# A change to a kernel

A Trainium2 kernel in raw Bass. Each change is traced through the code before it is run; then its result is given, and at the end why.

## The inputs

From the reference program:

~~~python
kernel_name = 'mk_gnn_ffn_d1_gnn_r8_351ed9'
~~~

The reference program's inputs, by name, type and shape:

~~~text
x: float32 [6250, 256]
src: int32 [206250]
dst: int32 [206250]
L0_gnn_W: float32 [4, 256, 64]
L0_gnn_a_src: float32 [4, 64]
L0_gnn_a_dst: float32 [4, 64]
L0_ffn_gate_w: float32 [256, 16]
L0_ffn_gate_b: float32 [16]
L0_ffn_w1: float32 [16, 256, 512]
L0_ffn_b1: float32 [16, 512]
L0_ffn_w2: float32 [16, 512, 256]
L0_ffn_b2: float32 [16, 256]
L0_ffn_gamma: float32 [256]
L0_ffn_beta: float32 [256]
~~~

## The kernel

This version passes the check below. Parts that the changes do not touch are left out, as marked.

~~~python
from contextlib import ExitStack
import concourse.bass as bass
from concourse import mybir
F32 = mybir.dt.float32
I32 = mybir.dt.int32
BF16 = mybir.dt.bfloat16
ALU = mybir.AluOpType
ACT = mybir.ActivationFunctionType
AX = mybir.AxisListType
P = 128
G = 4
RING = 8
# ... lines 13 to 20 left out
BATCH = 3
TINY = 1e-30
RMAX = bass.bass_isa.ReduceOp.max
# ... lines 24 to 29 stand in the diff
    counted = rounds is None
    if counted:
        rounds = (count - head - tail) // unroll
    def peeled(i):
        for stage, lag in stages:
            if 0 <= i - lag and (not counted or i - lag < count):
                stage(i - lag, (i - lag) % unroll, (i - lag) // unroll)
    for i in range(head):
        peeled(i)
    with eng.Fori(0, rounds) as r:
        for u in range(unroll):
            for stage, lag in stages:
                at = head + u - lag
                stage(r * unroll + at, at % unroll, r + at // unroll)
    if counted:
        for i in range(head + rounds * unroll, count + last):
            peeled(i)
        return
    for i in range(last):
        for stage, lag in stages:
# ... lines 50 to 55 stand in the diff
    N, D = out.shape
    HEADS, DH = a_src.shape
    EXPERTS, _, F = w1.shape
    TOP = 2
    NT = -(-N // P)
    REST = N - (NT - 1) * P
    KD = D // P
    FC = F // P
    ROW = D + HEADS
# ... lines 65 to 70 stand in the diff
    FULL_CHUNKS = E // P
    KEPT = NT - 1 - 32
    DR, HEAD = 4, 12
    MOST = (N * TOP + EXPERTS * (P - 1)) // P
    TILES = HEAD + -(-(MOST - HEAD) // DR) * DR
    assert N * TOP // P > HEAD
# ... lines 77 to 81 left out
    def sem(name):
        return nc.alloc_semaphore(name=name)
# ... lines 84 to 89 left out
    with whole:
# ... lines 91 to 102 left out
        iota_f = sb(attention, "iota_f", [P, 512])
# ... lines 104 to 112 left out
        visit_base = sb(graph, "visit_base", [P, VISITS])
        visit_tile = sb(graph, "visit_tile", [1, VISITS], I32)
        visit_group = sb(graph, "visit_group", [1, VISITS], I32)
        visit_word = sb(graph, "visit_word", [1, VISITS], I32)
# ... lines 117 to 119 left out
        BULK = 6
        def bulk_rstd(step, stats, at, ready):
# ... lines 122 to 127 left out
            nc.vector.scalar_tensor_tensor(out=a, in0=b, scalar=1.0 / D, in1=a, op0=ALU.mult, op1=ALU.add).then_inc(ready, 1)
        def stepper(eng, semaphore, base=0):
            count = [0]
            def step(instruction):
                count[0] += 1
                instruction.then_inc(semaphore, 1)
                eng.wait_ge(semaphore, base + count[0])
            return step
        apart = sem("apart")
# ... lines 137 to 139 left out
        PART = (NT - 1) // XC
# ... lines 141 to 155 left out
        with ExitStack() as ctx:
# ... lines 157 to 183 left out
            def _(sp):
# ... lines 185 to 227 left out
            def _(act):
# ... lines 229 to 236 left out
                def root(part, at):
                    act.wait_ge(a_var, part + 1)
                    nc.scalar.activation(rstd[:, at], ln_tmp[:, 0, at], ACT.Sqrt, bias=eps_col[:, 0:1]).then_inc(a_root, 1)
# ... lines 240 to 256 left out
            def _(pool):
# ... lines 258 to 260 left out
                nc.gpsimd.iota(iota_i[:, :], [[1, 512]], base=0, channel_multiplier=0).then_inc(a_const, 1)
                nc.gpsimd.iota(iota_pi[:, :], [[1, 1]], base=0, channel_multiplier=1).then_inc(a_const, 1)
                pool.wait_ge(a_identz, 1)
                nc.gpsimd.affine_select(out=ident[:, :], in_=ident[:, :], compare_op=ALU.not_equal, fill=1.0,
                                        base=0, pattern=[[-1, P]], channel_multiplier=1).then_inc(a_const, 1)
                def arrive(part):
                    pool.wait_ge(a_x[part], 16)
                    pool.sem_inc(a_arrived, 1)
                def arrive_turned(pieces):
                    for i in pieces:
                        pool.wait_ge(a_xT[i], 16)
                        pool.sem_inc(a_turned, 1)
# ... lines 273 to 289 left out
            def _(dve):
# ... lines 291 to 296 left out
                for k in range(2):
                    nc.vector.tensor_tensor(wprod[:, k, :, :], wcat[:, :, 0:D], over(rows_bc[:, k * D:(k + 1) * D].unsqueeze(1), [P, KD, D]),
                                            ALU.mult).then_inc(a_wprod, 1)
# ... lines 300 to 303 left out
                def centre(c):
                    dve.wait_ge(a_sums, 1)
                    nc.vector.scalar_tensor_tensor(out=centred[:, c, :], in0=psW[:, 0:D + 2 * HEADS], scalar=-1.0 / D, in1=wcat[:, c, :],
                                                   op0=ALU.mult, op1=ALU.add).then_inc(a_centred, 1)
# ... lines 308 to 325 left out
                def next_part(t, s, r):
# ... lines 327 to 347 left out
                def find_spread(i, lo, hi):
# ... lines 349 to 351 left out
                    nc.vector.tensor_scalar(spread[:, i, HEADS:SH], spread[:, i, SH:SH + HEADS], -1.0, None, ALU.mult).then_inc(a_spread, 1)
                def aside(t, s, r):
# ... lines 354 to 362 left out
                    if t == TABLES + 3:
# ... lines 364 to 367 left out
                        nc.vector.tensor_scalar(below[:, 0, 0:VISITS], iota_f[:, 0:VISITS], thr[:, 2:3], None, ALU.is_ge).then_inc(a_ge, 1)
                        nc.vector.tensor_scalar(below[:, 1, 0:GROUPS], iota_f[:, 0:GROUPS], thr[:, 1:2], None, ALU.is_gt).then_inc(a_ge, 1)
                    if t == TABLES + 6:
                        dve.wait_ge(a_cnt, 2)
                        step(nc.vector.tensor_scalar(visit_base[:, :], psA[1][:, 0:VISITS], -float(P), None, ALU.mult))
                        step(nc.vector.tensor_copy(visit_tile[:, :], psA[1][0:1, 0:VISITS]))
                        step(nc.vector.scalar_tensor_tensor(out=visit_group[:, :], in0=psA[1][0:1, 0:VISITS], scalar=-1.0,
                                                            in1=iota_f[0:1, 0:VISITS], op0=ALU.mult, op1=ALU.add))
                        step(nc.vector.tensor_scalar(visit_slot[:, :], visit_group[:, :], RING - 1, None, ALU.bitwise_and))
# ... lines 377 to 382 stand in the diff
                    if t == EARLY + 5:
                        dve.wait_ge(a_edges[0], 16)
                        step(nc.vector.tensor_scalar(dst_mod[:, :], dst_raw[:, :], P - 1, None, ALU.bitwise_and))
                        nc.vector.tensor_copy(dst_mod_h[:, :], dst_mod[:, :]).then_inc(a_mod, 1)
                pipeline(dve, NT, PART, PART, [(next_part, 0), (aside, 0), (copy_es, 3)], tail=PART + 1)
# ... lines 388 to 394 left out
                nc.vector.tensor_scalar(npass_i[:, :], npass_f[:, 1:2], float(PASSES_MAX), None, ALU.min).then_inc(a_passes, 1)
# ... lines 396 to 399 left out
            def _(pe):
# ... lines 401 to 405 left out
                def aside(t, s, r):
# ... lines 407 to 411 left out
                    if t == TABLES + 4:
                        pe.wait_ge(a_ge, 2)
                        nc.tensor.matmul(psA[1][:, 0:VISITS], ones[0:NT, :], below[0:NT, 0, 0:VISITS], start=True, stop=True).then_inc(a_cnt, 1)
                        nc.tensor.matmul(psA[2][:, 0:GROUPS], ones[0:NT, :], below[0:NT, 1, 0:GROUPS], start=True, stop=True).then_inc(a_cnt, 1)
# ... lines 416 to 430 left out
        nc.all_engine_barrier()
        b_vstep = sem("b_vstep")
        b_pstep = sem("b_pstep"); b_nodes = sem("b_nodes")
# ... lines 434 to 440 stand in the diff
        b_fstep = sem("b_fstep"); b_rden = sem("b_rden"); b_scaled = sem("b_scaled"); b_added = sem("b_added")
        b_stats = sem("b_stats"); b_var = sem("b_var")
        SETTLED = 3 * PART
# ... lines 444 to 449 stand in the diff
            decided = sb(ctx, "decided", [P, NT, HEADS])
            pass_tmp = sb(ctx, "pass_tmp", [P, NT, HEADS])
            passes_left = sb(ctx, "passes_left", [P, 32])
            rden_b = pass_tmp
            stats_b = decided[:, :, :].rearrange("p t h -> p (t h)")[:, 0:PART * 6].rearrange("p (t c) -> p t c", c=6)
            ring = sb(ctx, "ring", [P, RING, G, ROW])
            es_edge = sb(ctx, "es_edge", [P, 4, G, HEADS])
            S = xs[:, KEPT:KEPT + 2 * SR, :].rearrange("p (s o) c -> p s (o c)", o=2).rearrange("p s (g e) -> p s g e", g=G)
            ST = xs[:, KEPT + 2 * SR:KEPT + 4 * SR, :].rearrange("p (s o) c -> p s (o c)", o=2)
            dst_bc = sb(ctx, "dst_bc", [P, RING, G * P], BF16)
            earg = sb(ctx, "earg", [P, 4, 3, G * HEADS])
            msg = sb(ctx, "msg", [P, SR, G, ROW])
            psE = [ps(ctx, f"psEb{i}") for i in range(SR // 2)]
            psM = [ps(ctx, f"psMb{i}") for i in range(2)]
            psP = [ps(ctx, f"psPb{i}") for i in range(2)]
            def dest_of(s):
                return psE[s // 2][:, (s % 2) * G * SH:(s % 2 + 1) * G * SH]
            block = ctx.enter_context(nc.Block())
            @block.sync
            def _(sp):
                npass = sp.value_load(npass_i[0:1, 0:1], min_val=1, max_val=PASSES_MAX)
                with sp.Fori(0, npass) as k:
                    def uses(s):
                        return len(range(s, GROUPS, RING))
                    def relay(g, s, r):
                        sp.wait_ge(b_landed[s], 16 * G * (k * uses(s) + r + 1))
                        sp.nop().then_inc(b_group, 1)
                    def load_pair(g, at):
                        sp.dma_start(dst_bc[:, 2 * at:2 * at + 2, :].rearrange("p o f -> p (o f)"),
# ... lines 479 to 516 stand in the diff
                            nc.gpsimd.indirect_dma_start(ring[:, s, c, :], None, z_table,
# ... lines 518 to 538 stand in the diff
                                                      over(level[:, :].unsqueeze(1), [P, NT, HEADS]), ALU.add))
                    pass_step(nc.vector.scalar_tensor_tensor(out=pass_tmp[:, :, :], in0=pass_tmp[:, :, :], scalar=SLOPE,
                                                             in1=pass_tmp[:, :, :], op0=ALU.mult, op1=ALU.max))
                    pass_step(nc.vector.scalar_tensor_tensor(out=nodes[:, :, HEADS:SH], in0=decided[:, :, :], scalar=FAR,
                                                             in1=pass_tmp[:, :, :], op0=ALU.mult, op1=ALU.add))
# ... lines 544 to 546 left out
                    pass_step(nc.vector.tensor_scalar(passes_left[:, 2:3], passes_left[:, 1:2], -1.0, 1.0, ALU.mult, ALU.add))
                    for h in range(HEADS):
                        nc.vector.tensor_tensor(acc[:, :, h * DH:(h + 1) * DH], acc[:, :, h * DH:(h + 1) * DH],
# ... lines 550 to 601 stand in the diff
                            nc.vector.tensor_scalar(at, at, passes_left[:, 1:2], passes_left[:, 2:3], ALU.mult, ALU.add).then_inc(b_rden, 1)
# ... lines 603 to 669 stand in the diff
                    def weight(v, s, r):
                        n = v - CLOSED - 1 if isinstance(v, int) else -1
# ... lines 672 to 711 stand in the diff
        c_root = sem("c_root"); c_gate = sem("c_gate"); c_xn = sem("c_xn"); c_xT_ps = sem("c_xT_ps")
        c_xT = sem("c_xT"); c_log_ps = sem("c_log_ps"); c_log = sem("c_log"); c_gap = sem("c_gap")
        c_exp = sem("c_exp"); c_strict = sem("c_strict"); c_taken = sem("c_taken"); c_rank = sem("c_rank")
        c_b1 = sem("c_b1"); c_b1_ps = sem("c_b1_ps"); c_iota = sem("c_iota");
        c_valid = sem("c_valid"); c_saved = [sem(f"c_saved{i}") for i in range(4)]
        c_slot = sem("c_slot"); c_low = sem("c_low"); c_eq = sem("c_eq"); c_by_tile = sem("c_by_tile")
        c_x = [sem(f"c_x{i}") for i in range(3)]
        c_past = sem("c_past"); c_past_ps = sem("c_past_ps")
        c_by_part = sem("c_by_part"); c_listed = sem("c_listed")
        with ExitStack() as ctx:
# ... lines 722 to 734 left out
            total = sb(ctx, "total", [P, EXPERTS, NT])
            upto = sb(ctx, "upto", [P, EXPERTS, NT])
            resets = sb(ctx, "resets", [P, EXPERTS, NT])
            reverse_i = sb(ctx, "reverse_i", [P, EXPERTS], I32)
            reverse = sb(ctx, "reverse", [P, EXPERTS])
# ... lines 740 to 745 left out
            iota_h = sb(ctx, "iota_h", [P, P], BF16)
            tile_h = sb(ctx, "tile_h", [P, NT], BF16)
# ... lines 748 to 763 left out
            def _(sp):
                for i, lo in enumerate((KEPT, 2 * PART, 3 * PART)):
                    hi = (i + 2) * PART
                    sp.dma_start(xs[:, lo:hi, :], x[:, lo:hi, :]).then_inc(c_x[i], 16)
# ... lines 768 to 777 left out
            def _(pool):
                nc.gpsimd.iota(reverse_i[:, :], [[-1, EXPERTS]], base=EXPERTS, channel_multiplier=0).then_inc(c_iota, 1)
                nc.gpsimd.memset(valid[:, :], 1.0).then_inc(c_valid, 1)
                pool.wait_ge(c_valid, 1)
                nc.gpsimd.affine_select(out=valid[:, NT - 1:NT], in_=valid[:, NT - 1:NT], compare_op=ALU.is_ge, fill=0.0,
                                        base=REST - 1, pattern=[[0, 1]], channel_multiplier=-1).then_inc(c_iota, 1)
                nc.gpsimd.affine_select(out=strict[:, :], in_=ones[:, :], compare_op=ALU.is_gt, fill=0.0,
                                        base=0, pattern=[[1, P]], channel_multiplier=-1).then_inc(c_strict, 1)
                for landed in c_x:
                    pool.wait_ge(landed, 16)
                    pool.sem_inc(c_arrived, 1)
                for n, (k, lo, hi) in enumerate(LISTS):
# ... lines 790 to 792 left out
                    nc.gpsimd.tensor_tensor(high[:, n % LR, 0:hi - lo, 0, :], high[:, n % LR, 0:hi - lo, 2, :],
                                            over(tile_h[:, lo:hi].unsqueeze(2), [P, hi - lo, TILES]), ALU.mult).then_inc(c_by_tile, 1)
            @block.scalar
            def _(act):
                def root(part, at):
                    if not (isinstance(part, int) and part == 0):
                        act.wait_ge(c_var, part)
                    nc.scalar.activation(rstd[:, at], ln_tmp[:, 0, at], ACT.Sqrt, bias=eps_col[:, 0:1]).then_inc(c_root, 1)
# ... lines 801 to 810 left out
                def weight(t, s, r):
# ... lines 812 to 830 left out
            def _(pe):
# ... lines 832 to 859 left out
                for n, (k, lo, hi) in enumerate(LISTS):
# ... lines 861 to 869 left out
                    rounds = (hi - lo - 2) // 4
# ... lines 871 to 877 left out
            def _(dve):
                step = stepper(dve, c_vstep)
                late = slice(SETTLED, NT)
# ... lines 881 to 883 left out
                def tile_stats(t):
                    nc.vector.bn_stats(stats[:, bass.ds(t, 1), :].rearrange("p o s -> p (o s)"),
                                       xs[:, bass.ds(t, 1), :].rearrange("p o c -> p (o c)")).then_inc(c_stats, 1)
# ... lines 887 to 899 stand in the diff
                    return n, slice(XC * PART, NT) if n == 1 else bass.ds((r + 1) * PART, PART)
                def add_sums(t, s, r):
                    static = isinstance(r, int)
                    if static and r >= XC or s % 2 or s >= 8:
                        return
                    n, _ = part_of(r)
                    if s == 0 and not (static and r == 0):
# ... lines 907 to 913 stand in the diff
                        return
                    at = bass.ds((r + 1) * PART + s // 2 * BATCH, BATCH)
                    nc.vector.tensor_tensor(xs[:, at, :], xs[:, at, :], acc[:, at, 0:D], ALU.add).then_inc(c_added, 1)
                def next_part(t, s, r):
                    static = isinstance(r, int)
# ... lines 919 to 921 left out
                    if s % 2 and s < 8 and (n == PART or s == 1):
                        dve.wait_ge(c_added, r * (PART // BATCH) + s // 2 + 1)
                        for u in range(s // 2 * BATCH, min(s // 2 * BATCH + BATCH, n)):
# ... lines 925 to 931 left out
                def norm(t, s, r):
                    if not early(t, 4):
                        dve.wait_ge(c_xT_ps, t - 3)
                        dve.wait_ge(c_saved[s % 4], 16 * (r * (PART // 4) + s // 4))
                    nc.vector.tensor_scalar(xn[:, s % 4, :], xs[:, bass.ds(t, 1), :].rearrange("p o c -> p (o c)"),
                                            mean[:, bass.ds(t, 1)], rstd[:, bass.ds(t, 1)],
                                            ALU.subtract, ALU.mult).then_inc(c_xn, 1)
                def keep_logit(t, s, r):
# ... lines 940 to 946 stand in the diff
                for k in range(TOP):
                    step(nc.vector.tensor_reduce(top[:, k, :], logits[:, :, :], AX.X, ALU.max))
                    step(nc.vector.tensor_tensor(work[:, :, :], logits[:, :, :], over(top[:, k, :].unsqueeze(2), wide), ALU.is_equal))
                    step(nc.vector.tensor_tensor(work[:, :, :], work[:, :, :], rev, ALU.mult))
                    step(nc.vector.tensor_reduce(best[:, :], work[:, :, :], AX.X, ALU.max))
                    step(nc.vector.tensor_tensor(hot[:, k, :, :], rev, over(best[:, :].unsqueeze(2), wide), ALU.is_equal))
                    if k < TOP - 1:
                        step(nc.vector.scalar_tensor_tensor(out=logits[:, :, :], in0=hot[:, k, :, :], scalar=-FAR,
                                                            in1=logits[:, :, :], op0=ALU.mult, op1=ALU.add))
                nc.vector.tensor_tensor(gap[:, 0, :], top[:, 1, :], top[:, 0, :], ALU.subtract).then_inc(c_gap, 1)
                step(nc.vector.tensor_tensor(taken[:, :, :], hot[:, 0, :, :], hot[:, 1, :, :], ALU.add))
                nc.vector.tensor_tensor(taken[:, :, :], taken[:, :, :], over(valid[:, :].unsqueeze(2), wide), ALU.mult).then_inc(c_taken, 1)
# ... lines 959 to 987 left out
                nc.vector.tensor_scalar(past[:, :], iota_f[0:EXPERTS, 0:TILES], own_end[:, 0:1], None, ALU.is_ge).then_inc(c_past, 1)
# ... lines 989 to 1036 left out
        with ExitStack() as ctx:
# ... lines 1038 to 1050 left out
            def _(sp):
# ... lines 1052 to 1060 left out
            def _(pool):
                def fetch(j, s, r):
# ... lines 1063 to 1065 left out
                    pool.sem_inc(apart, 1)
                    nc.gpsimd.indirect_dma_start(rows_sb[:, s, :], None, norm_rows,
                                                 bass.IndirectOffsetOnAxis(ap=src_sb[:, s, :], axis=0)).then_inc(d_rows[s], 16)
                def put(j, s, r):
                    pool.wait_ge(d_y, j + 1)
                    pool.wait_ge(d_dst, j + 1)
                    pool.sem_inc(apart, 1)
                    nc.gpsimd.indirect_dma_start(pair_rows, bass.IndirectOffsetOnAxis(ap=dst_sb[:, s, :], axis=0),
                                                 y_sb[:, s, :], None).then_inc(d_stored[s], 16)
                rounds = load_rounds(pool)
                pipeline(pool, None, DR, HEAD, [(fetch, 0), (put, DR + 2)], rounds=rounds)
                for s in range(DR):
                    pool.wait_ge(d_stored[s], rounds * 16 + 16 * (HEAD // DR))
                pool.sem_inc(d_done, 1)
            @block.tensor
            def _(pe):
# ... lines 1082 to 1109 left out
            def _(act):
# ... lines 1111 to 1120 left out
                def relu(j, s, r):
# ... lines 1122 to 1125 left out
                    for f in range(FC):
                        last = nc.scalar.activation(hid[:, s % 2, f, :], psH[s % 2][:, f * P:(f + 1) * P], ACT.Relu,
                                                    bias=b1T[:, bass.ds(e, 1), f:f + 1].rearrange("p o f -> p (o f)"))
# ... lines 1129 to 1131 left out
            def _(dve):
# ... lines 1133 to 1164 left out
        with ExitStack() as ctx:
# ... lines 1166 to 1171 left out
            def _(act):
                def root(t, s, r):
                    act.wait_ge(e_var, t + 1)
                    nc.scalar.activation(mv[:, s, 8:9], mv[:, s, 7:8], ACT.Sqrt, bias=eps_col[:, 0:1]).then_inc(e_root, 1)
# ... lines 1176 to 1185 left out
            def _(pe):
# ... lines 1187 to 1199 left out
            def _(dve):
# ... lines 1201 to 1203 left out
                def variance(t, s, r):
                    dve.wait_ge(e_sum, t + 1)
                    dve.sem_inc(apart, 1)
# ... lines 1207 to 1210 left out
                def scale(t, s, r):
                    if not early(t, ER):
                        dve.wait_ge(e_out[s], 16 * r)
                    nc.vector.scalar_tensor_tensor(out=y[:, s, :], in0=psS[s % DG][:, 0:D], scalar=mv[:, s, 6:7], in1=affine[:, 0:D],
                                                   op0=ALU.subtract, op1=ALU.mult).then_inc(e_fin, 1)
# ... lines 1216 to 1218 left out
            def _(pool):
                def spread_second(t, s, r):
                    if not early(t, DG):
                        pool.wait_ge(e_ps, t - DG + 1)
                    nc.gpsimd.tensor_tensor(diag[:, s % DG, 1, :], ident[:, :], over(share[:, 1, bass.ds(t, 1)], [P, P]), ALU.mult).then_inc(e_diag2, 1)
# ... lines 1224 to 1229 left out
            def _(sp):
# ... lines 1231 to 1252 left out
def kernel(**inputs):
# ... lines 1254 to 1280 left out
    for name, a in laid.items():
        a = _np.ascontiguousarray(a)
        arrays[f"in_{name}_dram"] = a
        args.append(nc.dram_tensor(f"in_{name}_dram", a.shape, _mybir.dt.from_np(a.dtype), kind="ExternalInput").ap())
# ... lines 1285 to 1288 left out
~~~

## The check

Each version is built for the chip and then run in the instruction-level simulator with its race detector on. The run must end, and the outputs must be finite and agree with the reference within bounds. A version can fail by a data race, a semaphore race, a deadlock, NaN or inf, wrong values, a read of memory that it has not written, or a refusal by the build. The simulator fills memory that was never written with NaN and refuses most reads of bytes that still belong to an earlier tile. The race detector takes semaphore waits and drains, with what follows from them, as order. Queue order serves between TensorE's matmuls and transposes, except in the row-tile case below; on another engine it does not order a compute instruction's write after an earlier compute instruction's read, whatever the distance. It also counts as data races, when nothing orders them, two engines on one PSUM bank and 32-partition quadrant, reads included; two matmuls from different row tiles of one tiling mode into one bank and quadrant; and two Pool instructions in which different Q7 cores both read or both write the same 16 partitions, the cores being counted from each operand's start partition. A wait on an engine's compute instruction covers its earlier compute instructions. Most reads of SBUF or PSUM bytes last written under another tensor's name are refused, padding included.

## Change 1, to the kernel above

~~~diff
--- before.py
+++ after.py
@@ -24,6 +24,7 @@
 PAD_DST = 1 << 20
 AHEAD = 6
 ZR = 12
+SOON = AHEAD + 1
 def pipeline(eng, count, unroll, head, stages, tail=0, rounds=None):
     last = max(lag for _, lag in stages)
     head = -(-head // unroll) * unroll
@@ -50,6 +51,12 @@
             if i < lag:
                 at = head + i - lag
                 stage(rounds * unroll + at, at % unroll, rounds + at // unroll)
+def written_out(count, unroll, stages):
+    for i in range(count + max(lag for _, lag in stages)):
+        for stage, lag in stages:
+            v = i - lag
+            if 0 <= v < count:
+                stage(v, v % unroll, v // unroll)
 def early(item, depth):
     return isinstance(item, int) and item < depth
 def gnn_moe_kernel(nc, E, x, x_turned, src_cols, dst_cols, dst_flat, dst_last, W, a_src, a_dst, gate_w, gate_b, w1, b1, w2, b2, gamma, beta, out):
@@ -65,6 +72,8 @@
     CHUNKS = -(-E // P)
     GROUPS = -(-CHUNKS // G)
     assert GROUPS * G * P > E
+    TILE_SPAN = 1 << (NT - 1).bit_length()
+    assert GROUPS * RING * TILE_SPAN < 1 << 24
     FULL = E // (G * P)
     VISITS = FULL + NT
     BLOCKS = -(-CHUNKS // P)
@@ -377,6 +386,8 @@
                         step(nc.vector.tensor_copy(visit_word[:, :], visit_slot[:, :]))
                         step(nc.vector.scalar_tensor_tensor(out=visit_word[:, MSG_TO_ACC:VISITS], in0=visit_tile[:, 0:VISITS - MSG_TO_ACC],
                                                             scalar=float(RING), in1=visit_slot[:, MSG_TO_ACC:VISITS], op0=ALU.mult, op1=ALU.add))
+                        step(nc.vector.scalar_tensor_tensor(out=visit_word[:, 0:VISITS - SOON], in0=visit_group[:, SOON:VISITS],
+                                                            scalar=float(RING * TILE_SPAN), in1=visit_word[:, 0:VISITS - SOON], op0=ALU.mult, op1=ALU.add))
                         step(nc.vector.memset(group_free[:, 0:RING], 0))
                         step(nc.vector.tensor_tensor(group_free[:, RING - 1:GROUPS + 1], psA[2][0:1, 0:GROUPS - RING + 2],
                                                      iota_f[0:1, 0:GROUPS - RING + 2], ALU.add))
@@ -434,7 +445,7 @@
         b_landed = [sem(f"b_landed{i}") for i in range(RING)]
         b_group = sem("b_group");
         PAIRED, PAIRS = RING // 2, -(-GROUPS // 2)
-        b_dst = [sem(f"b_dst{i}") for i in range(PAIRED)]; b_rows = sem("b_rows"); b_begun = sem("b_begun")
+        b_dst = [sem(f"b_dst{i}") for i in range(PAIRED)]; b_rows = sem("b_rows"); b_over = sem("b_over"); b_go = sem("b_go")
         b_S = sem("b_S"); b_ST = sem("b_ST")
         b_dest = sem("b_dest"); b_estep = sem("b_estep"); b_arg = sem("b_arg"); b_p = sem("b_p")
         b_msg = sem("b_msg"); b_sum = sem("b_sum"); b_acc = sem("b_acc"); b_es = sem("b_es")
@@ -444,6 +455,8 @@
         CLOSED = VISITS - 1 - (NT - SETTLED)
         assert CLOSED >= 0 and CLOSED + 11 >= 2 * 8 + (VISITS - 2 * 8) // 8 * 8
         SH = 2 * HEADS
+        PASS_STEPS = 8
+        FIN_STEPS = 2 + BULK - 1
         SR = 8
         with ExitStack() as ctx:
             nodes = sb(ctx, "nodes", [P, NT, SH])
@@ -479,38 +492,42 @@
                                      over(dst_rows[bass.ds(g * (G * P), 2 * G * P)].unsqueeze(0), [P, 2 * G * P])).then_inc(b_dst[at], 16)
                     def replace_pair(g, at):
                         done = sp.value_load(group_free[0:1, bass.ds(g + 1, 1)], min_val=1, max_val=VISITS)
-                        sp.wait_ge(b_ST, k * VISITS + done)
+                        sp.wait_ge(b_ST, done)
                         load_pair(g, at)
                     def relay_pair(at, r):
-                        sp.wait_ge(b_dst[at], 16 * (k * len(range(at, PAIRS, PAIRED)) + r + 1))
+                        sp.wait_ge(b_dst[at], 16 * (r + 1))
                         sp.nop().then_inc(b_rows, 1)
-                    sp.wait_ge(b_begun, k + 1)
                     for at in range(PAIRED):
                         load_pair(2 * at, at)
                     for at in range(PAIRED - 1):
                         relay_pair(at, 0)
-                    rounds = GROUPS // RING - 1
-                    with sp.Fori(0, rounds) as r:
-                        for s in range(RING):
-                            if s % 2 == 0:
-                                relay_pair((s // 2 - 1) % PAIRED, r + (s > 0))
-                            relay(r * RING + s, s, r)
-                            if s % 2:
-                                replace_pair((r + 1) * RING + s - 1, s // 2)
-                    for g in range(rounds * RING, GROUPS):
+                    for g in range(GROUPS):
                         pair = g // 2 + PAIRED - 1
                         if g % 2 == 0 and pair < PAIRS:
                             relay_pair(pair % PAIRED, pair // PAIRED)
                         relay(g, g % RING, g // RING)
                         if g % 2 and g // 2 + PAIRED < PAIRS:
                             replace_pair(g + RING - 1, g // 2 % PAIRED)
+                    for at in range(PAIRED):
+                        sp.wait_ge(b_dst[at], 16 * len(range(at, PAIRS, PAIRED)))
+                    for done, total in ((b_group, GROUPS), (b_rows, PAIRS), (b_S, VISITS), (b_ST, VISITS), (b_dest, VISITS), (b_estep, 3 * VISITS),
+                                        (b_arg, VISITS), (b_p, VISITS), (b_msg, VISITS + 1), (b_sum, VISITS), (b_acc, VISITS), (b_es, VISITS),
+                                        (b_fstep, FIN_STEPS), (b_rden, 1), (b_scaled, SETTLED), (b_added, PART // BATCH), (b_stats, PART),
+                                        (b_var, 1), (b_pstep, PASS_STEPS), (b_nodes, 1)):
+                        sp.wait_ge(done, total)
+                    sp.wait_ge(b_over, 4 * k + 4)
+                    sp.sem_inc(apart, 1)
+                    for done in (*b_dst, b_group, b_rows, b_S, b_ST, b_dest, b_estep, b_arg, b_p, b_msg, b_sum, b_acc, b_es,
+                                 b_fstep, b_rden, b_scaled, b_added, b_stats, b_var, b_pstep, b_nodes):
+                        sp.sem_clear(done)
+                    sp.sem_inc(b_go, 1)
             @block.gpsimd
             def _(pool):
                 npass = pool.value_load(npass_i[0:1, 0:1], min_val=1, max_val=PASSES_MAX)
                 with pool.Fori(0, npass) as k:
                     def gather(g, s, r):
                         done = pool.value_load(group_free[0:1, bass.ds(g, 1)], min_val=0, max_val=VISITS)
-                        pool.wait_ge(b_msg, k * VISITS + done + 1)
+                        pool.wait_ge(b_msg, done + 1)
                         pool.sem_inc(apart, 1)
                         for c in range(G):
                             at = src_idx[:, g * G + c:g * G + c + 1]
@@ -518,21 +535,21 @@
                                                          bass.IndirectOffsetOnAxis(ap=at, axis=0)).then_inc(b_landed[s], 16)
                     for g in range(GROUPS):
                         gather(g, g % RING, g // RING)
+                    pool.sem_inc(b_over, 1)
+                    pool.wait_ge(b_go, k + 1)
             @block.vector
             def _(dve):
                 step = stepper(dve, b_vstep)
-                dve.sem_inc(b_msg, 1)
                 step(nc.vector.tensor_copy(nodes[:, :, 0:HEADS], esed[:, :, HEADS:SH]))
                 step(nc.vector.tensor_copy(passes_left[:, 0:1], npass_i[:, :]))
                 npass = dve.value_load(npass_i[0:1, 0:1], min_val=1, max_val=PASSES_MAX)
                 with dve.Fori(0, npass) as k:
-                    dve.sem_inc(b_begun, 1)
-                    PASS_STEPS = 8
+                    dve.sem_inc(b_msg, 1)
                     made = [0]
                     def pass_step(instruction):
                         made[0] += 1
                         instruction.then_inc(b_pstep, 1)
-                        dve.wait_ge(b_pstep, k * PASS_STEPS + made[0])
+                        dve.wait_ge(b_pstep, made[0])
                     den = acc[:, :, D:ROW]
                     pass_step(nc.vector.tensor_scalar(decided[:, :, :], den, DECIDED, None, ALU.is_ge))
                     pass_step(nc.vector.tensor_tensor(pass_tmp[:, :, :], esed[:, :, HEADS:SH],
@@ -550,52 +567,53 @@
                                                        over(decided[:, :, h:h + 1], [P, NT, DH]), ALU.mult)
                     assert made[0] == PASS_STEPS
                     nc.vector.tensor_tensor(den, den, decided[:, :, :], ALU.mult).then_inc(b_nodes, 1)
-                    dve.wait_ge(b_nodes, k + 1)
+                    dve.wait_ge(b_nodes, 1)
                     dve.sem_inc(apart, 1)
-                    base = k * VISITS
                     def make_ST(v, s, r):
-                        group = dve.value_load(visit_group[0:1, bass.ds(v, 1)], min_val=0, max_val=GROUPS - 1)
+                        if early(v, SOON):
+                            group = dve.value_load(visit_group[0:1, v:v + 1], min_val=0, max_val=GROUPS - 1)
+                        else:
+                            group = (word[0] >> (RING * TILE_SPAN).bit_length() - 1).with_bounds(min_val=0, max_val=GROUPS - 1)
                         slot = group & (RING - 1)
-                        dve.wait_ge(b_rows, k * PAIRS + (group >> 1) + 1)
+                        dve.wait_ge(b_rows, (group >> 1) + 1)
                         if not early(v, SR):
-                            dve.wait_ge(b_dest, base + v - SR + 1)
+                            dve.wait_ge(b_dest, v - SR + 1)
                         nc.vector.tensor_scalar(ST[:, s, :], dst_bc[:, bass.ds(slot, 1), :].rearrange("p o f -> p (o f)"), iota_p[:, 0:1], None, ALU.is_equal).then_inc(b_ST, 1)
                     def one_hot(v, s, r):
-                        dve.wait_ge(b_p, base + v + 1)
+                        dve.wait_ge(b_p, v + 1)
                         if not early(v, SR):
-                            dve.wait_ge(b_sum, base + v - SR + 1)
+                            dve.wait_ge(b_sum, v - SR + 1)
                         nc.vector.tensor_tensor(S[:, s, :, :], over(iota_f[:, 0:P].unsqueeze(1), [P, G, P]),
                                                 over(psP[s % 2][:, G * HEADS:G * HEADS + G].unsqueeze(2), [P, G, P]), ALU.is_equal).then_inc(b_S, 1)
                     def e_add(v, s, r):
-                        dve.wait_ge(b_es, base + v + 1)
+                        dve.wait_ge(b_es, v + 1)
                         both = v + 2 - s % 2
-                        dve.wait_ge(b_dest, base + (min(both, VISITS) if isinstance(v, int) else both))
+                        dve.wait_ge(b_dest, (min(both, VISITS) if isinstance(v, int) else both))
                         dest = dest_of(s).rearrange("p (g c) -> p g c", g=G)
                         nc.vector.tensor_tensor(earg[:, s % 4, 0, :].rearrange("p (g h) -> p g h", g=G),
                                                 es_edge[:, s % 4, :, :], dest[:, :, 0:HEADS], ALU.add).then_inc(b_estep, 1)
                     def e_lrelu(v, s, r):
-                        dve.wait_ge(b_estep, 3 * base + 3 * v + 1)
+                        dve.wait_ge(b_estep, 3 * v + 1)
                         nc.vector.scalar_tensor_tensor(out=earg[:, s % 4, 1, :], in0=earg[:, s % 4, 0, :], scalar=SLOPE,
                                                        in1=earg[:, s % 4, 0, :], op0=ALU.mult, op1=ALU.max).then_inc(b_estep, 1)
                     def e_shift(v, s, r):
-                        dve.wait_ge(b_estep, 3 * base + 3 * v + 2)
+                        dve.wait_ge(b_estep, 3 * v + 2)
                         dest = dest_of(s).rearrange("p (g c) -> p g c", g=G)
                         nc.vector.tensor_tensor(earg[:, s % 4, 2, :].rearrange("p (g h) -> p g h", g=G),
                                                 earg[:, s % 4, 1, :].rearrange("p (g h) -> p g h", g=G),
                                                 dest[:, :, HEADS:SH], ALU.subtract).then_inc(b_estep, 1)
                     def e_clamp(v, s, r):
-                        dve.wait_ge(b_estep, 3 * base + 3 * v + 3)
+                        dve.wait_ge(b_estep, 3 * v + 3)
                         nc.vector.tensor_scalar(earg[:, s % 4, 0, :], earg[:, s % 4, 2, :], 0.0, None, ALU.min).then_inc(b_arg, 1)
-                    FIN_STEPS = 2 + BULK - 1
                     settled = [0]
                     def fin_step(instruction):
                         settled[0] += 1
                         instruction.then_inc(b_fstep, 1)
-                        dve.wait_ge(b_fstep, k * FIN_STEPS + settled[0])
+                        dve.wait_ge(b_fstep, settled[0])
                     def settle(v, s, r):
                         n = v - CLOSED if isinstance(v, int) else -1
                         if n == 0:
-                            dve.wait_ge(b_acc, base + CLOSED + 1)
+                            dve.wait_ge(b_acc, CLOSED + 1)
                             at = rden_b[:, 0:SETTLED, :]
                             fin_step(nc.vector.tensor_scalar(at, acc[:, 0:SETTLED, D:ROW], TINY, None, ALU.max))
                             fin_step(nc.vector.reciprocal(at, at))
@@ -603,67 +621,70 @@
                         m = n - 3
                         if 0 <= m < PART // BATCH:
                             at = slice(m * BATCH, (m + 1) * BATCH)
-                            dve.wait_ge(b_scaled, k * SETTLED + at.stop)
+                            dve.wait_ge(b_scaled, at.stop)
                             nc.vector.scalar_tensor_tensor(out=xs[:, at, :], in0=acc[:, at, 0:D], scalar=passes_left[:, 1:2], in1=xs[:, at, :],
                                                            op0=ALU.mult, op1=ALU.add).then_inc(b_added, 1)
                         m = n - 4
                         if 0 <= m < PART // BATCH:
-                            dve.wait_ge(b_added, k * (PART // BATCH) + m + 1)
+                            dve.wait_ge(b_added, m + 1)
                             for t in range(m * BATCH, (m + 1) * BATCH):
                                 nc.vector.bn_stats(stats_b[:, t, :], xs[:, t, :]).then_inc(b_stats, 1)
                         if n == 5 + PART // BATCH:
-                            dve.wait_ge(b_stats, k * PART + PART)
+                            dve.wait_ge(b_stats, PART)
                             bulk_rstd(fin_step, stats_b, slice(0, PART), b_var)
                             assert settled[0] == FIN_STEPS
                     word = [None]
                     def look_up(v, s, r):
-                        word[0] = dve.value_load(visit_word[0:1, bass.ds(v, 1)], min_val=0, max_val=RING * NT - 1)
+                        word[0] = dve.value_load(visit_word[0:1, v:v + 1], min_val=0, max_val=GROUPS * RING * TILE_SPAN - 1)
                     def message(v, s, r):
                         slot = word[0] & (RING - 1)
-                        dve.wait_ge(b_p, base + v + 1)
+                        dve.wait_ge(b_p, v + 1)
                         nc.vector.tensor_tensor(msg[:, s, :, 0:D].rearrange("p g (h d) -> p g h d", h=HEADS),
                                                 ring[:, bass.ds(slot, 1), :, 0:D].rearrange("p o g (h d) -> p (o g) h d", h=HEADS),
                                                 over(psP[s % 2][:, 0:G * HEADS].rearrange("p (g h) -> p g h", g=G).unsqueeze(3),
                                                      [P, G, HEADS, DH]), ALU.mult).then_inc(b_msg, 1)
                     def accumulate(v, s, r):
                         if isinstance(v, int) and v + MSG_TO_ACC >= VISITS:
-                            tile = dve.value_load(visit_tile[0:1, bass.ds(v, 1)], min_val=0, max_val=NT - 1)
+                            tile = dve.value_load(visit_tile[0:1, v:v + 1], min_val=0, max_val=NT - 1)
                         else:
-                            tile = (word[0] >> (RING.bit_length() - 1)).with_bounds(min_val=0, max_val=NT - 1)
-                        dve.wait_ge(b_sum, base + v + 1)
+                            tile = ((word[0] >> (RING.bit_length() - 1)) & (TILE_SPAN - 1)).with_bounds(min_val=0, max_val=NT - 1)
+                        dve.wait_ge(b_sum, v + 1)
                         if not early(v, 1):
-                            dve.wait_ge(b_acc, base + v)
+                            dve.wait_ge(b_acc, v)
                         at = acc[:, bass.ds(tile, 1), :].rearrange("p o c -> p (o c)")
                         nc.vector.tensor_tensor(at, at, psM[s % 2][:, 0:ROW], ALU.add).then_inc(b_acc, 1)
-                    pipeline(dve, VISITS, SR, 2 * SR, [(settle, 11), (look_up, AHEAD + 1), (e_add, AHEAD), (make_ST, 0), (e_lrelu, AHEAD),
+                    written_out(VISITS, SR, [(settle, 11), (look_up, AHEAD + 1), (e_add, AHEAD), (make_ST, 0), (e_lrelu, AHEAD),
                                                        (accumulate, AHEAD + 1 + MSG_TO_ACC), (e_shift, AHEAD), (one_hot, AHEAD + 1),
                                                        (e_clamp, AHEAD), (message, AHEAD + 1)])
-                    dve.wait_ge(b_acc, base + VISITS)
-                    dve.wait_ge(b_scaled, k * SETTLED + SETTLED)
-                    dve.wait_ge(b_var, k + 1)
+                    dve.wait_ge(b_acc, VISITS)
+                    dve.wait_ge(b_scaled, SETTLED)
+                    dve.wait_ge(b_var, 1)
+                    dve.sem_inc(b_over, 1)
+                    dve.wait_ge(b_go, k + 1)
             @block.scalar
             def _(act):
                 npass = act.value_load(npass_i[0:1, 0:1], min_val=1, max_val=PASSES_MAX)
                 with act.Fori(0, npass) as k:
-                    base = k * VISITS
+                    held = []
                     def locate(v, s, r):
-                        group = act.value_load(visit_group[0:1, bass.ds(v, 1)], min_val=0, max_val=GROUPS - 1)
+                        group = held.pop(0)
                         if not early(v, 2):
-                            act.wait_ge(b_msg, base + v)
+                            act.wait_ge(b_msg, v)
                         nc.scalar.activation(psP[s % 2][:, G * HEADS:G * HEADS + G], dst_col[:, bass.ds(group * G, G)], ACT.Identity,
-                                             bias=visit_base[:, bass.ds(v, 1)])
+                                             bias=visit_base[:, v:v + 1])
                     def open_group(v, s, r):
-                        group = act.value_load(visit_group[0:1, bass.ds(v, 1)], min_val=0, max_val=GROUPS - 1)
+                        group = act.value_load(visit_group[0:1, v:v + 1], min_val=0, max_val=GROUPS - 1)
+                        held.append(group)
                         slot = group & (RING - 1)
-                        act.wait_ge(b_group, k * GROUPS + group + 1)
+                        act.wait_ge(b_group, group + 1)
                         if not early(v, 4):
-                            act.wait_ge(b_arg, base + v - 3)
+                            act.wait_ge(b_arg, v - 3)
                         nc.scalar.copy(es_edge[:, s % 4, :, :],
                                        ring[:, bass.ds(slot, 1), :, D:ROW].rearrange("p o g h -> p (o g) h")).then_inc(b_es, 1)
                     def exponent(v, s, r):
-                        act.wait_ge(b_arg, base + v + 1)
+                        act.wait_ge(b_arg, v + 1)
                         if not early(v, SR):
-                            act.wait_ge(b_sum, base + v - SR + 1)
+                            act.wait_ge(b_sum, v - SR + 1)
                         nc.scalar.activation(msg[:, s, :, D:ROW], earg[:, s % 4, 0, :].rearrange("p (g h) -> p g h", g=G),
                                              ACT.Exp)
                         nc.scalar.activation(psP[s % 2][:, 0:G * HEADS], earg[:, s % 4, 0, :], ACT.Exp).then_inc(b_p, 1)
@@ -672,40 +693,43 @@
                         if not 0 <= n < SETTLED // BATCH:
                             return
                         if n == 0:
-                            act.wait_ge(b_rden, k + 1)
+                            act.wait_ge(b_rden, 1)
                         for t in range(n * BATCH, (n + 1) * BATCH):
                             for h in range(HEADS):
                                 at = acc[:, t, h * DH:(h + 1) * DH]
                                 last = nc.scalar.activation(at, at, ACT.Copy, scale=rden_b[:, t, h:h + 1])
                             last.then_inc(b_scaled, 1)
-                    pipeline(act, VISITS, SR, 2 * SR, [(open_group, AHEAD + 2), (locate, AHEAD + 3), (exponent, AHEAD + 3), (weight, 12)])
+                    written_out(VISITS, SR, [(open_group, AHEAD + 2), (locate, AHEAD + 3), (exponent, AHEAD + 3), (weight, 12)])
+                    act.sem_inc(b_over, 1)
+                    act.wait_ge(b_go, k + 1)
             @block.tensor
             def _(pe):
                 npass = pe.value_load(npass_i[0:1, 0:1], min_val=1, max_val=PASSES_MAX)
                 with pe.Fori(0, npass) as k:
-                    base = k * VISITS
-                    pe.wait_ge(b_nodes, k + 1)
+                    pe.wait_ge(b_nodes, 1)
                     pe.sem_inc(apart, 1)
                     def destination(v, s, r):
-                        tile = pe.value_load(visit_tile[0:1, bass.ds(v, 1)], min_val=0, max_val=NT - 1)
-                        pe.wait_ge(b_ST, base + v + 1)
+                        tile = pe.value_load(visit_tile[0:1, v:v + 1], min_val=0, max_val=NT - 1)
+                        pe.wait_ge(b_ST, v + 1)
                         if s % 2 == 0 and not early(v, SR):
-                            pe.wait_ge(b_arg, base + v - SR + 2)
+                            pe.wait_ge(b_arg, v - SR + 2)
                         for c in range(G):
                             last = nc.tensor.matmul(dest_of(s)[:, c * SH:(c + 1) * SH], ST[:, s, c * P:(c + 1) * P],
                                                     nodes[:, bass.ds(tile, 1), :].rearrange("p o c -> p (o c)"),
                                                     start=True, stop=True)
                         last.then_inc(b_dest, 1)
                     def weigh(v, s, r):
-                        pe.wait_ge(b_msg, base + v + 2)
-                        pe.wait_ge(b_S, base + v + 1)
+                        pe.wait_ge(b_msg, v + 2)
+                        pe.wait_ge(b_S, v + 1)
                         if not early(v, 2):
-                            pe.wait_ge(b_acc, base + v - 1)
+                            pe.wait_ge(b_acc, v - 1)
                         for c in range(G):
                             last = nc.tensor.matmul(psM[s % 2][:, 0:ROW], S[:, s, c, :], msg[:, s, c, :],
                                                     start=c == 0, stop=c == G - 1)
                         last.then_inc(b_sum, 1)
-                    pipeline(pe, VISITS, SR, 2 * SR, [(destination, 0), (weigh, AHEAD + 1)])
+                    written_out(VISITS, SR, [(destination, 0), (weigh, AHEAD + 1)])
+                    pe.sem_inc(b_over, 1)
+                    pe.wait_ge(b_go, k + 1)
         graph.close()
         c_bulk = sem("c_bulk"); c_rden = sem("c_rden"); c_scaled = sem("c_scaled"); c_arrived = sem("c_arrived")
         c_added = sem("c_added"); c_vstep = sem("c_vstep"); c_stats = sem("c_stats"); c_var = sem("c_var")
@@ -887,13 +911,19 @@
                 def invert(part, at, part_step):
                     dve.wait_ge(c_root, part + 1)
                     part_step(nc.vector.reciprocal(rstd[:, at], rstd[:, at]))
-                dve.wait_ge(c_iota, 2)
-                step(nc.vector.tensor_copy(reverse[:, :], reverse_i[:, :]))
-                step(nc.vector.tensor_copy(iota_h[:, :], iota_f[:, 0:P]))
-                step(nc.vector.tensor_scalar(tile_h[:, :], iota_f[:, 0:NT], 1.0, None, ALU.add))
-                step(nc.vector.memset(resets[:, :, :], 1.0))
-                step(nc.vector.memset(resets[:, :, 0:1], 0.0))
                 invert(0, first, step)
+                def setup(t, s, r):
+                    if not isinstance(r, int) or r:
+                        return
+                    if s == 4:
+                        step(nc.vector.tensor_copy(iota_h[:, :], iota_f[:, 0:P]))
+                        nc.vector.tensor_scalar(tile_h[:, :], iota_f[:, 0:NT], 1.0, None, ALU.add)
+                    if s == 6:
+                        step(nc.vector.memset(resets[:, :, :], 1.0))
+                        nc.vector.memset(resets[:, :, 0:1], 0.0)
+                    if s == 9:
+                        dve.wait_ge(c_iota, 2)
+                        step(nc.vector.tensor_copy(reverse[:, :], reverse_i[:, :]))
                 stepping = [None]
                 def part_of(r):
                     n = 1 if isinstance(r, int) and r == XC - 1 else PART
@@ -907,7 +937,7 @@
                         dve.wait_ge(c_arrived, (min(r + 1, len(c_x)) if static else r + 1))
                         dve.wait_ge(c_scaled, NT - SETTLED)
                     if static and r == 0 and s // 2 * BATCH + BATCH > KEPT - PART >= s // 2 * BATCH:
-                        dve.wait_ge(c_arrived, 1)
+                        dve.wait_ge(c_x[0], 16)
                     if n == 1:
                         if s == 0:
                             nc.vector.tensor_tensor(xs[:, NT - 1, :], xs[:, NT - 1, :], acc[:, NT - 1, 0:D], ALU.add).then_inc(c_added, 1)
@@ -940,7 +970,7 @@
                     dve.wait_ge(c_log_ps, t + 1)
                     nc.vector.tensor_tensor(logits[:, bass.ds(t, 1), :].rearrange("p o e -> p (o e)"), psL[s % 2][:, 0:EXPERTS],
                                             gate_row[:, :], ALU.add).then_inc(c_log, 1)
-                pipeline(dve, NT, PART, PART, [(add_sums, 0), (norm, 0), (next_part, 0), (keep_logit, 3)], tail=PART + 1)
+                pipeline(dve, NT, PART, PART, [(add_sums, 0), (norm, 0), (next_part, 0), (setup, 0), (keep_logit, 3)], tail=PART + 1)
                 dve.wait_ge(c_log, NT)
                 rev = over(reverse[:, :].unsqueeze(1), [P, NT, EXPERTS])
                 wide = [P, NT, EXPERTS]
~~~

### Trace

1. Hunks in order.
 - `SOON = AHEAD + 1` = 7.
 - `written_out` unrolls a pipeline fully.
 - `TILE_SPAN` and a bound of 2^24.
 - A new step packs `visit_group` into `visit_word`.
 - `b_begun` goes; `b_over` and `b_go` come.
 - `PASS_STEPS` and `FIN_STEPS` move out.
 - SP: rounds unrolled, waits for totals, then 20 names cleared each pass.
 - Pool, DVE, ACT, PE: the k terms go; each ends a pass with `b_over` +1 and a wait on `b_go`.
 - `make_ST` and `accumulate` decode `word`; ACT keeps `held`.
 - Phase C: `setup` moves five small writes into the pipeline; one `c_arrived` wait becomes `c_x[0]`.

2. Sizes. `add_sums` covers 4 batches of 3 per part, so PART = 12. The x loads start at KEPT, 24, 36 and end at 24, 36, 48, which fits XC = 4, NT = 49, KEPT = 16, SETTLED = 36. `TILE_SPAN = 1 << (48).bit_length()` = 64, at least NT.

3. Does the packed word decode? Before the new step, word[j] = slot[j] + 8·tile[j − MSG_TO_ACC], below 512. The new step adds 512·group[j+7] for j in 0..VISITS−8. The DVE computes in fp32, exact below 2^24, and the assert bounds GROUPS·512. The input and output are the same I32 row at partition 0, and the preceding `step` waits, so the in-place read sees finished data. Both operands lie in one quadrant.
 Largest group: v − tile ≤ FULL, and `GROUPS * G * P > E` gives FULL ≤ GROUPS − 1. The load bound GROUPS·512 − 1 holds.

4. Is `word[0]` the right visit in `make_ST`? In trip i the order is settle, `look_up(i-7)`, e_add, `make_ST(i)`. At i = 6, `early` loads directly. At i = 7, look_up(0) fetches word[0], whose high bits are group[7]. At i = VISITS−1, word index VISITS−8 is the last one packed. The shift parses as `>> (10 - 1)` = 9, correct for 512.
 `accumulate` at trip i takes visit i−7−MSG_TO_ACC from word[i−7], shifted by 3 and masked with 63. Visits past the end load `visit_tile` directly. `message` masks with 7.

5. `held`: at i = 8 open_group(0) appends; at i = 9 open_group(1) appends, then locate(0) pops visit 0. At the end every append has been popped.

6. `written_out` versus `pipeline`: the same i order and the same stage order, with s = v % 8. All v are now ints, so does `settle` misfire for small v? n = v − CLOSED is negative, and the printed tests are n == 0, 0 <= m, and n == 9. n reaches NT − SETTLED = 13, so n == 0 and n == 9 fire once each, and each `0 <= m` test fires for m = 0 to 3. `weight` has 0 <= n < 12, giving 36 `b_scaled`. One line of settle is left out, but its n test sits under the same values as before.

7. Totals that SP waits for. b_pstep 8, b_nodes 1; b_fstep 2 + 5 = 7 = FIN_STEPS; b_rden 1; b_scaled 36; b_added 4; b_stats 12; b_var 1. b_estep has 3 per visit, b_msg has VISITS + 1 with the pass-start increment, and, apart from those counted next, the rest have VISITS.
 b_rows: three relays first, then g even relays pair g//2 + 3 below PAIRS, ending at PAIRS. b_group: GROUPS nops. b_dst: four initial pairs, then odd g loads pair g//2 + 4 below PAIRS, so each slot receives 16·len(range(at, PAIRS, 4)). No total is short, so this point does not hang.

8. SP order against the old rounds. g = 0: relay pair 3, relay group 0. g = 1: relay group 1, then `replace_pair(8, 0)`. g = 2: relay pair 4, slot 0, r = 1. The old loop gave (s//2−1)%4 with r + (s>0), and replaced 8 at s = 1: identical. `b_ST >= done` now counts within the pass, as do `done + 1` for gather and `(group >> 1) + 1` for make_ST.

9. Could a clear meet an unfinished wait or increment? Pool, DVE, ACT and PE raise `b_over` after their last wait on a cleared name, and then stop at `b_go >= k+1`. SP needs 4k+4, and no engine can add a fifth before `b_go`. A sequencer increment with no covering wait or drain before it does not prove that engine instructions completed (the Trainium skill's PSUM page warns of this for nops), but the SP total waits cover those through increments attached to the instructions. Gathers still flying after Pool's `b_over` are covered because SP's relays waited on every `b_landed`. `b_landed` itself is not cleared and keeps `k * uses(s)`. DMA counts are waited at full multiples of 16, as the skill's DMA page requires. This closes on all three sides.

10. Start of the next pass. SP clears, raises `b_go`, and loops without needing it. Its `load_pair` into `dst_bc` follows its wait on b_ST = VISITS, so the old readers have finished; b_dst was cleared earlier on the same sequencer with no DMA outstanding. DVE's `sem_inc(b_msg)` follows `b_go`, which follows the clear. PE's `b_nodes >= 1` cannot see the stale 1, for the same reason. Gathers overwrite ring slots only after `b_go`. In pass 0, removing `b_begun` leaves the load after `all_engine_barrier`, and DVE's two preliminary steps do not touch `dst_bc`.

11. Message counts: b_msg starts at 1, so message v makes v+2. `weigh` waits v+2 and `locate` waits v (message v−2 done, freeing psP of that parity). The per-pass meaning equals the old one with base.

12. Phase C `setup`. r is the int 0 only in peeled trips 0..11, so s = 4, 6, 9 each occur once and the stepper counts stay static. The full memset of `resets` is stepped before its first column is rewritten. Do `tile_h` and the second memset finish before use? The next step (at s = 6, then s = 9) waits on a later DVE instruction, which covers them. `reverse` waits `c_iota` 2, which also precedes the reading of `valid`; Pool's two increments need only its own work. `rev`, `taken` and the lists come after the pipeline. The readers of `iota_h` lie in left-out lines.

13. `c_x[0] >= 16`: at s = 2 the batch is tiles 15..17, the first containing tile 16, which that DMA brings; tiles 18..23 follow on DVE. The semaphore receives one DMA only, so 16 means landed. For this DMA, waiting on it directly proves the same as the relay.

14. Weighing. The riskiest new access is the per-pass `sp.sem_clear(done)`; it is closed by the total waits together with `sp.wait_ge(b_over, 4 * k + 4)` before it and `b_go` after it. The packing is closed by the 2^24 assert and SOON matching look_up's lag. No fault was found; what remains is the builder's treatment of the much longer unrolled loop bodies, and the left-out lines. The forecast is a pass.

Verdict before the run: it passes the check (chance of passing: 83 in 100).

### Result

The version passed the check. It also gave the right result on a Trainium2 chip.

## Why change 1 passed

A near version failed with a semaphore race:

~~~text
SemaphoreRace: Pool (I-71452) drains, which waits for semaphore $108  to reach 3200, the software DGE's count for the DMAs it queued on it, but the semaphore is at 0 after being decremented or cleared without a dma_reset: on hardware Pool is still waiting (dma_reset the semaphore before clearing it).
~~~

From that version to this one:

~~~diff
--- before.py
+++ after.py
@@ -486,5 +486,5 @@
                         return len(range(s, GROUPS, RING))
                     def relay(g, s, r):
-                        sp.wait_ge(b_landed[s], 16 * G * (r + 1))
+                        sp.wait_ge(b_landed[s], 16 * G * (k * uses(s) + r + 1))
                         sp.nop().then_inc(b_group, 1)
                     def load_pair(g, at):
@@ -509,6 +509,4 @@
                         if g % 2 and g // 2 + PAIRED < PAIRS:
                             replace_pair(g + RING - 1, g // 2 % PAIRED)
-                    for s in range(RING):
-                        sp.wait_ge(b_landed[s], 16 * G * uses(s))
                     for at in range(PAIRED):
                         sp.wait_ge(b_dst[at], 16 * len(range(at, PAIRS, PAIRED)))
@@ -520,5 +518,5 @@
                     sp.wait_ge(b_over, 4 * k + 4)
                     sp.sem_inc(apart, 1)
-                    for done in (*b_landed, *b_dst, b_group, b_rows, b_S, b_ST, b_dest, b_estep, b_arg, b_p, b_msg, b_sum, b_acc, b_es,
+                    for done in (*b_dst, b_group, b_rows, b_S, b_ST, b_dest, b_estep, b_arg, b_p, b_msg, b_sum, b_acc, b_es,
                                  b_fstep, b_rden, b_scaled, b_added, b_stats, b_var, b_pstep, b_nodes):
                         sp.sem_clear(done)
~~~

The change clears semaphores at the end of every pass. The place where that could most easily have broken is `b_landed`, which Pool's `indirect_dma_start` raises. In the passing version the clear list begins `*b_dst`, and `relay` still waits for `16 * G * (k * uses(s) + r + 1)`, so `b_landed` runs on across passes and its value stays equal to what the software DGE has counted.

The near version waits for `16 * G * (r + 1)` and clears `*b_landed`. Its message says that Pool drains, waiting for semaphore $108 to reach 3200, the software DGE's own count for the DMAs queued on it, while the semaphore stands at 0 without a `dma_reset`. $108 is likely one of the `b_landed` semaphores; the message prints no name. 3200 is 50 groups of `16 * G` = 64. Waiting for every gather to land before the clear does not help, because the count lives outside the semaphore.

The deciding rule comes from the message. `b_dst` is raised by `sp.dma_start`, which the Trainium skill's DMA page classes as hardware DGE, and clearing it passed.

The remaining clears come after the total waits and `sp.wait_ge(b_over, 4 * k + 4)`, and the engines resume only on `b_go`.

The trace in hindsight. The forecast was right. Step 9 decided it: the total waits, the four `b_over` increments and `b_go` order the clears, and it noted that `b_landed` "is not cleared and keeps `k * uses(s)`". It did not see why that matters: the software DGE's count must agree with the semaphore.

Step 1 is false in "20 names cleared each pass": the list holds `b_dst` and 20 others, 21 names, and 24 semaphores with `PAIRED` = 4.

Step 6 is false in "One line of settle is left out": that line, the `tensor_scalar` that raises `b_rden`, stands in the kernel listing between the two hunks, and it sits under `n == 0`. Its conclusion holds.

Step 2's XC = 4 was inferred, since its line is left out. Step 12 left the readers of `iota_h` open, and step 14 the builder's treatment of the long unrolled bodies; the pass settles both for the checked run.

To carry over. When a loop begins to clear its semaphores each pass, sort them by who raises them: one raised by software-DGE DMAs issued from Pool must run on, or have a `dma_reset` before the clear, even when every DMA has landed.
